# A change to a kernel

A Trainium2 kernel in raw Bass. Each change is traced through the code before it is run; then its result is given, and at the end why.

## The inputs

The reference program's inputs, by name, type and shape:

~~~text
x: float32 [4, 256, 256]
ctx_2048: float32 [4, 256, 256]
mask_BxS2_bk0: bool [4, 256]
L0_attn_Wqkv: float32 [256, 768]
L0_attn_Wo: float32 [256, 256]
L0_ffn_gate_w: float32 [8, 256]
L0_ffn_w1: float32 [8, 176, 256]
L0_ffn_w2: float32 [8, 176, 256]
L0_ffn_w3: float32 [8, 256, 176]
L0_ffn_sw1: float32 [352, 256]
L0_ffn_sw2: float32 [352, 256]
L0_ffn_sw3: float32 [256, 352]
~~~

## The kernel

This version passes the check below. Parts that the changes do not touch are left out, as marked.

~~~python
from contextlib import ExitStack
import concourse.bass as bass
from concourse import mybir
ALU = mybir.AluOpType
ACT = mybir.ActivationFunctionType
AX = mybir.AxisListType
F32 = mybir.dt.float32
F32R = mybir.dt.float32r
BF16 = mybir.dt.bfloat16
FP16 = mybir.dt.float16
U8 = mybir.dt.uint8
P = 128
B, S, C = 4, 256, 256
NT = S // P
KC = C // P
H, DH = 16, 16
PAIRS = H // 2
SLOT = 64
KROWS = 3 * DH
G = 4
NG = H // G
VP = DH + 1
E, I, IS = 8, 176, 352
FT = 14
FE = E * I // P
GT = 512
EPS = 1e-5
NEG = -1e30
def decoder_layer(nc, x, ctx, ctx_t, mask, wqkv, wo, gate, w1, w2, w3, cos, sin, out):
    with ExitStack() as es:
        def sb(name, shape, dt=F32):
            return es.enter_context(nc.sbuf_tensor(name, shape, dt))
        def raw_and_lo(alloc, name, shape):
            with nc.sbuf_tensor(name + "_raw", shape, F32) as raw:
                pass
            return raw, alloc(name + "_lo", shape, F32R)
        attention = ExitStack()
        def sa(name, shape, dt=F32):
            return attention.enter_context(nc.sbuf_tensor(name, shape, dt))
        def sem(name):
            return es.enter_context(nc.semaphore(name))
        comb_dram = nc.dram_tensor("comb_dram", (E, B * S), F32, kind="Internal").ap()
        res = sb("res", [P, B * NT, C])
        gate_raw, gate_lo = raw_and_lo(sb, "gate", [P, KC, E])
        gate_hi = sb("gate_hi", [P, KC, E], F32R)
        w1_raw, w1_lo = raw_and_lo(sb, "w1", [P, KC, FT * P])
        w2_raw, w2_lo = raw_and_lo(sb, "w2", [P, KC, FT * P])
        w2_hi = sb("w2_hi", [P, KC, FT * P], F32R)
        w1_hi = sb("w1_hi", [P, KC, FT * P], F32R)
        cos_t = sb("cos_t", [P, NT, DH // 2])
        sin_t = sb("sin_t", [P, NT, 2, DH // 2])
# ... lines 52 to 110 left out
        attention.close()
        w3_raw, w3_lo = raw_and_lo(sb, "w3", [P, FT, C])
        w3_hi = sb("w3_hi", [P, FT, C], F32R)
        h_s = sb("h_s", [P, 2, GT])
        h_c = sb("h_c", [P, 2, GT])
# ... lines 116 to 118 left out
        bank = [es.enter_context(nc.psum_tensor(f"bank{i}", [P, 512], F32)) for i in range(8)]
# ... lines 120 to 122 left out
        h1_bank, h2_bank = [bank[3], bank[4]], [bank[5], bank[6]]
        def y_tile(t):
            return bank[t // 2][:, t % 2 * C:(t % 2 + 1) * C]
        names = """x_in0 x_in1 x_in2 x_in3 w_in wo_in gate_in w1_in w2_in w3_in tab_in mask_in ctx_in ctxt_in
        const pool_chain dve_chain wqkv_hi_ok wqkv_ok wo_ok gate_ok w1_ok w2_ok w3_ok mask_ok
        qk_ps v_ps rope_ok rot_ok v_hi v_mid
        stk_hi stk_lo st_ps st_ok sm_ps sm_max mt_ps mt_ok shift_ok
        s_ps p_exp p_masked p_hi p_lo o_ps o_ok on_ok ot_ps oh_ok ol_ok wo_ps x1_ok
        ctx_ok xs_ps xs_ok xp_ok xpt_ps xph_ok xpl_ok ro_ps x2_ok
        lg_ps g_ready g_exp_ok comb_ok ct_ps ct_ok ct_out cb_in h_ps1 h_ps2 hs_ok hg_ok hc_ok hhi_ok hlo_ok
        w3_done y_ps y_ok out_done""".split()
        names += [f"{n}{i}" for n in ("ln_mv", "ln_rstd", "ln_xn", "xnt_ps", "xn_hi_ok", "xn_lo_ok") for i in range(3)]
        s = {n: sem(n) for n in names}
        block = es.enter_context(nc.Block())
        def head(g, i):
            return 2 * (G * (g // 2) + i) + g % 2
        def halves(a_hi, a_lo, b_hi, b_lo):
            return ((a_hi, b_hi), (a_hi, b_lo), (a_lo, b_hi))
        UPW = FT * P * KC // 512
        CB = sum(1 for e in range(E) for r in range(e * I, (e + 1) * I) if r == e * I or r % P == 0)
        PERIOD = 36.0
        START = {
            "ln1": 0, "ln1n": 1, "xt": 2, "v": 5, "qk0": 6, "vm": 7, "qk1": 8, "sh0": 9, "tr0": 11, "sh1": 12, "tr1": 14,
            "m0": 17, "m1": 19, "m2": 21, "m3": 23, "m4": 25, "m5": 27, "mt": 29,
            "s0": 33, "s1": 37, "h0": 36.5, "pv0": 41.5, "s2": 42, "h1": 41, "pv1": 46.5, "s3": 47, "h2": 46, "pv2": 51,
            "h3": 51.5, "pv3": 55, "ctx": 44,
            "on": 57, "ot": 60, "wo": 63, "ln2": 66, "ln2n": 68, "t2": 70, "xs": 73, "xc": 76, "pt": 78, "ro": 81,
            "ln3": 84, "ln3n": 86, "t3": 88, "lg": 91, "rk": 93, "ct": 96,
        }
        FFN = 4 * PERIOD + 30.0
        FFN_STEP = 3.9
        def order():
            steps = [(START[n] + PERIOD * b, n, b) for n in START for b in range(B)]
            steps += [(START["s0"] + 4.0 * i, "w12", i) for i in range(2 * UPW)]
            steps += [(START["tr1"] + 2 + PERIOD * (B - 1) + 1.5 * i, "w3", i) for i in range(FT)]
            steps += [(START["pv3"] + PERIOD * (B - 1) + 1, "cb", 0), (FFN + FFN_STEP * FT, "cb", 1)]
            steps += [(FFN + FFN_STEP * m, "ffn", m) for m in range(2 * FT)]
            return [(n, b) for _, n, b in sorted(steps)]
        @block.sync
        def _(sp):
            def load_x(b):
                sp.dma_start(res[:, b * NT:(b + 1) * NT, :],
                             x[b].rearrange("(t p) c -> p t c", p=P)).then_inc(s[f"x_in{b}"], 16)
            def load_ctx(b):
                sp.dma_start(ctx_raw[:], ctx[b].rearrange("(t p) c -> p t c", p=P)).then_inc(s["ctx_in"], 16)
                sp.dma_start(ctxt_raw[:], ctx_t[b].rearrange("(k p) n -> p k n", p=P)).then_inc(s["ctxt_in"], 16)
            def load_comb(g):
                sp.wait_ge(s["ct_out"], 16 * (GT // S) * (g + 1))
                for e in range(E):
                    r = e * I
                    while r < (e + 1) * I:
                        j, p0 = divmod(r, P)
                        n = min(P - p0, (e + 1) * I - r)
                        sp.dma_start(comb_b[p0:p0 + n, j, :],
                                     comb_dram[e:e + 1, g * GT:(g + 1) * GT].broadcast_to([n, GT]))\
                            .then_inc(s["cb_in"], 16)
                        r += n
            load_x(0)
            sp.dma_start(wqkv_raw[:], wqkv.rearrange("(k p) n -> p k n", p=P)).then_inc(s["w_in"], 16)
            sp.dma_start(cos_t[:], cos.rearrange("(t p) i -> p t i", p=P)).then_inc(s["tab_in"], 16)
            sp.dma_start(sin_t[:], sin.rearrange("(t p) a i -> p t a i", p=P)).then_inc(s["tab_in"], 16)
            load_x(1)
            sp.dma_start(wo_raw[:], wo.rearrange("(k p) n -> p k n", p=P)).then_inc(s["wo_in"], 16)
            sp.dma_start(gate_raw[:], gate.rearrange("(k p) n -> p k n", p=P)).then_inc(s["gate_in"], 16)
            sp.dma_start(mask_u8[:], mask[None, :, :].broadcast_to([P, B, S])).then_inc(s["mask_in"], 16)
            for part, b in order():
                if part == "mt":
                    sp.wait_ge(s["mt_ok"], b + 1)
                    for par in range(2):
                        sp.dma_start(q_t[SLOT * par + KROWS:SLOT * par + KROWS + 1, b % 2, :, :].bitcast(F32),
                                     negm_t[PAIRS * par:PAIRS * (par + 1), :, :].bitcast(F32))\
                            .then_inc(s["shift_ok"], 16)
                elif part == "ln1" and b == 0:
                    load_x(2)
                    load_x(3)
                    load_ctx(0)
                    sp.dma_start(w1_raw[:], w1.rearrange("(k p) n -> p k n", p=P)).then_inc(s["w1_in"], 16)
                    sp.dma_start(w2_raw[:], w2.rearrange("(k p) n -> p k n", p=P)).then_inc(s["w2_in"], 16)
                elif part == "ro" and b + 1 < B:
                    sp.wait_ge(s["ro_ps"], NT * (b + 1))
                    load_ctx(b + 1)
                elif part == "ct":
                    sp.wait_ge(s["ct_ok"], b + 1)
                    sp.dma_start(comb_dram[:, b * S:(b + 1) * S], comb_t[:].rearrange("e t p -> e (t p)"))\
                        .then_inc(s["ct_out"], 16)
                elif part == "cb":
                    if b:
                        sp.wait_ge(s["hc_ok"], FT)
                    else:
                        sp.wait_ge(s["s_ps"], 3 * NG * B)
                        sp.wait_ge(s["o_ps"], NG * B)
                    load_comb(b)
                elif part == "w3" and b == 0:
                    sp.wait_ge(s["st_ps"], 4 * NT * B)
                    sp.dma_start(w3_raw[:], w3.rearrange("(f p) c -> p f c", p=P)).then_inc(s["w3_in"], 16)
            for t in range(B * NT):
                sp.wait_ge(s["y_ok"], t + 1)
                sp.dma_start(out[t // NT, (t % NT) * P:(t % NT + 1) * P, :], res[:, t, :]).then_inc(s["out_done"], 16)
            sp.wait_ge(s["out_done"], 16 * B * NT)
        @block.gpsimd
        def _(eng):
            chain = [0]
            def link(ins):
                chain[0] += 1
                ins.then_inc(s["pool_chain"], 1)
                eng.wait_ge(s["pool_chain"], chain[0])
            def split(raw, hi, lo, ok):
                link(eng.tensor_scalar(hi, raw, 1.0, 0.0, ALU.mult, ALU.add))
                eng.tensor_tensor(lo, raw, hi.bitcast(F32), ALU.subtract).then_inc(ok, 1)
            eng.memset(pw[:], -0.5)
            eng.memset(ident_b[:], 0.0)
            eng.memset(causal_b[:], 0.0)
            eng.memset(earlier[:], 1.0)
            link(eng.memset(ident[:], 0.0))
            eng.affine_select(out=ident[:], in_=ident[:], compare_op=ALU.not_equal, fill=1.0, base=0,
                              pattern=[[-1, P]], channel_multiplier=1).then_inc(s["const"], 1)
            def ln_rstd(n, b):
                eng.wait_ge(s[f"ln_mv{n}"], b + 1)
                link(eng.tensor_scalar(vare[:, n, :], mv[:, n, :, 1], EPS, None, ALU.add))
                eng.tensor_tensor(rstd[:, n, :], vare[:, n, :], pw[:], ALU.pow).then_inc(s[f"ln_rstd{n}"], 1)
            def up_weights(i):
                name = ("w1", "w2")[i // UPW]
                raw, hi, lo = ((w1_raw, w1_hi, w1_lo), (w2_raw, w2_hi, w2_lo))[i // UPW]
                if i % UPW == 0:
                    eng.wait_ge(s[name + "_in"], 16)
                raw, hi, lo = (v[:].rearrange("p k n -> p (k n)")[:, i % UPW * 512:(i % UPW + 1) * 512]
                               for v in (raw, hi, lo))
                split(raw, hi, lo, s[name + "_ok"])
            for part, b in order():
                if part == "ln1":
                    ln_rstd(0, b)
                    if b == 0:
                        eng.affine_select(out=ident_b[:], in_=ident_b[:], compare_op=ALU.not_equal, fill=1.0, base=0,
                                          pattern=[[-1, P]], channel_multiplier=1)
# ... lines 257 to 260 left out
                elif part in ("qk0", "qk1"):
                    n = NT * b + int(part[-1])
                    eng.wait_ge(s["rope_ok"], n + 1)
                    if n >= 2:
                        eng.wait_ge(s["stk_hi"], n - 1)
                        eng.wait_ge(s["stk_lo"], n - 1)
                    eng.tensor_tensor(rot[:, n % 2].rearrange("p g (a i) -> p a g i", a=2), rope_c[:], rope_s[:], ALU.add)\
                        .then_inc(s["rot_ok"], 1)
                elif part in ("sh0", "sh1"):
# ... lines 270 to 273 left out
                    eng.tensor_tensor(stk[:, H:2 * H, 2 * DH:3 * DH], rot[:, n % 2, H:2 * H, :],
                                      stk[:, H:2 * H, 0:DH].bitcast(F32), ALU.subtract).then_inc(s["stk_lo"], 1)
                elif part == "m0" and b == 0:
                    eng.wait_ge(s["wo_in"], 16)
                    split(wo_raw[:], wo_hi[:], wo_lo[:], s["wo_ok"])
                    eng.wait_ge(s["gate_in"], 16)
                    split(gate_raw[:], gate_hi[:], gate_lo[:], s["gate_ok"])
                    eng.wait_ge(s["mask_in"], 16)
                    eng.tensor_scalar(mask_add[:], mask_u8[:], -1.0, -NEG, ALU.add, ALU.mult).then_inc(s["mask_ok"], 1)
                elif part in ("s0", "s1", "s2", "s3"):
                    g = int(part[1])
                    n = NG * b + g
                    for i in range(3):
                        eng.wait_ge(s["p_exp"], 3 * n + i + 1)
                        if i < 2:
                            v = prob[:, g % 2, i, :].rearrange("p (h q) -> p h q", h=2)[:, :, 0:P]
                        else:
                            v = prob[:, g % 2, i, :].rearrange("p (h q) -> p h q", h=G)
                        eng.affine_select(out=v, in_=v, compare_op=ALU.is_ge, fill=0.0, base=0,
# ... lines 293 to 301 left out
                elif part == "w3":
                    if b == 0:
                        eng.wait_ge(s["w3_in"], 16)
                    j = (b + FE) % FT
                    split(w3_raw[:, j], w3_hi[:, j], w3_lo[:, j], s["w3_ok"])
                elif part == "ln2":
# ... lines 308 to 311 left out
        def _(act):
            def halves_of(ps):
                return ps[:].rearrange("p (k t) -> p k t", k=KC)
            def xn_hi_copy(n, b, dst):
                act.wait_ge(s[f"xnt_ps{n}"], b + 1)
                act.copy(dst, halves_of(ps_x1 if n == 0 else ps_tail)).then_inc(s[f"xn_hi_ok{n}"], 1)
            for part, b in order():
                if part == "xt":
# ... lines 320 to 342 left out
                elif part in ("tr0", "tr1"):
# ... lines 344 to 347 left out
                    for c in range(4):
                        act.wait_ge(s["st_ps"], 4 * n + c + 1)
                        dst = q_t if c < 2 else k_t
                        act.copy(dst[:, b % 2, 4 * (c % 2):4 * (c % 2) + 4, t * P:(t + 1) * P],
                                 ps_st[c % 2][:].rearrange("p (j q) -> p j q", j=4)).then_inc(s["st_ok"], 1)
# ... lines 353 to 360 left out
                        n = 3 * (NG * b + g) + i
                        act.wait_ge(s["s_ps"], n + 1)
                        if NG * b + g >= 2:
                            act.wait_ge(s["p_lo"], NG * b + g - 1)
                        act.activation(prob[:, g % 2, i, :], ps_s[n % 2][:], ACT.Exp, scale=DH ** -0.5)\
                            .then_inc(s["p_exp"], 1)
                elif part[0] == "h":
                    g = int(part[1])
                    n = NG * b + g
                    act.wait_ge(s["p_masked"], 3 * n + 3)
                    if n >= 2:
                        act.wait_ge(s["o_ps"], n - 1)
                    act.copy(prob_hi[:, g % 2], prob[:, g % 2]).then_inc(s["p_hi"], 1)
                elif part == "ot":
                    act.wait_ge(s["ot_ps"], b + 1)
                    act.copy(tail_hi[:], halves_of(ps_tail)).then_inc(s["oh_ok"], 1)
                elif part == "t2":
                    xn_hi_copy(1, b, tail_hi[:])
                elif part == "xs":
                    act.wait_ge(s["xs_ok"], b + 1)
                    for t in range(NT):
                        act.activation(tail[:, t, :], tail[:, t, :], ACT.Exp, bias=xs_neg[:, t:t + 1],
                                       accum_out=xs_sum[:, t:t + 1]).then_inc(s["xp_ok"], 1)
                elif part == "pt":
                    act.wait_ge(s["xpt_ps"], b + 1)
                    act.copy(tail_hi[:], halves_of(ps_tail)).then_inc(s["xph_ok"], 1)
                elif part == "t3":
                    xn_hi_copy(2, b, x3_hi[:, :, b * S:(b + 1) * S])
                elif part == "lg":
                    act.wait_ge(s["g_ready"], b + 1)
                    act.activation(g_exp[:], g_sub[:], ACT.Exp).then_inc(s["g_exp_ok"], 1)
                elif part == "ct":
                    act.wait_ge(s["ct_ps"], b + 1)
                    if b:
                        act.wait_ge(s["ct_out"], 16 * b)
                    act.copy(comb_t[:], ps_tail[0:E, 0:S].rearrange("e (t q) -> e t q", t=NT)).then_inc(s["ct_ok"], 1)
                elif part == "ffn":
                    m = b
                    act.wait_ge(s["h_ps1"], m + 1)
                    if m >= 2:
                        act.wait_ge(s["hg_ok"], m - 1)
                    act.activation(h_s[:, m % 2], h1_bank[m % 2][:], ACT.Silu).then_inc(s["hs_ok"], 1)
                    act.wait_ge(s["hc_ok"], m + 1)
                    if m >= 2:
                        act.wait_ge(s["w3_done"], m - 1)
                    act.copy(h_hi[:, m % 2], h_c[:, m % 2]).then_inc(s["hhi_ok"], 1)
        @block.vector
        def _(dve):
            chain = [0]
            def link(ins):
                chain[0] += 1
                ins.then_inc(s["dve_chain"], 1)
                dve.wait_ge(s["dve_chain"], chain[0])
            def moments(b, n):
                for t in range(NT):
                    ins = dve.bn_stats(stats[:, n, t, :], res[:, NT * b + t, :])
                link(ins)
                for t in range(NT):
                    ins = dve.bn_aggr(mv[:, n, t, :], stats[:, n, t, :])
                ins.then_inc(s[f"ln_mv{n}"], 1)
            def normalise(b, n):
                dst = tail if n else xn1
                dve.wait_ge(s[f"ln_rstd{n}"], b + 1)
                if n == 0 and b:
                    dve.wait_ge(s["xnt_ps0"], b)
                if n:
                    dve.wait_ge(s["ot_ps" if n == 1 else "xpt_ps"], b + 1)
                for t in range(NT):
                    ins = dve.tensor_scalar(dst[:, t, :], res[:, NT * b + t, :], mv[:, n, t, 0:1],
                                            rstd[:, n, t:t + 1], ALU.subtract, ALU.mult)
                ins.then_inc(s[f"ln_xn{n}"], 1)
            def halves_of(ps):
                return ps[:].rearrange("p (k t) -> p k t", k=KC)
            def xn_lo_sub(n, b, hi, dst):
                dve.wait_ge(s[f"xn_hi_ok{n}"], b + 1)
                dve.tensor_tensor(dst, halves_of(ps_x1 if n == 0 else ps_tail), hi.bitcast(F32), ALU.subtract)\
                    .then_inc(s[f"xn_lo_ok{n}"], 1)
            def maxima(b, f):
                dve.wait_ge(s["sm_ps"], 12 * b + f + 1)
                t, w, j = (0, P, 4 * (f // 2)) if f < 4 else (1, S, 2 * ((f - 4) // 2))
                dve.tensor_reduce(negm[:, t, f % 2, j:j + 512 // w], ps_st[f % 2][:].rearrange("p (j k) -> p j k", k=w),
                                  AX.X, ALU.max, negate=True).then_inc(s["sm_max"], 1)
# ... lines 443 to 446 left out
            for part, b in order():
# ... lines 448 to 467 left out
                elif part in ("qk0", "qk1"):
# ... lines 469 to 481 left out
                    ins.then_inc(s["rope_ok"], 1)
                elif part[0] == "m" and part != "mt":
                    if b and part == "m0":
                        dve.wait_ge(s["mt_ps"], b)
                    for f in range(2):
# ... lines 487 to 509 left out
                elif part == "wo":
                    rb = res[:, NT * b:NT * (b + 1), :]
                    dve.wait_ge(s["wo_ps"], NT * (b + 1))
                    dve.tensor_tensor(rb, ps_tail[:].rearrange("p (t c) -> p t c", t=NT), rb, ALU.add)\
                        .then_inc(s["x1_ok"], 1)
                elif part == "ln2":
# ... lines 516 to 521 left out
                elif part == "xs":
# ... lines 523 to 528 left out
                    for t in range(NT):
                        ins = dve.tensor_tensor_reduce(tail[:, t, :], ps_tail[:, t * S:(t + 1) * S], mask_add[:, b, :],
                                                       C ** -0.5, -3e38, ALU.add, ALU.max, xs_max[:, t:t + 1])
                    link(ins)
                    dve.tensor_scalar(xs_neg[:], xs_max[:], -1.0, None, ALU.mult).then_inc(s["xs_ok"], 1)
# ... lines 534 to 541 left out
                elif part == "ro":
                    dve.wait_ge(s["ro_ps"], NT * (b + 1))
                    for t in range(NT):
                        r1 = res[:, NT * b + t, :]
                        dve.scalar_tensor_tensor(out=r1, in0=ps_tail[:, t * C:(t + 1) * C], scalar=xs_coef[:, t:t + 1],
                                                 in1=r1, op0=ALU.mult, op1=ALU.add).then_inc(s["x2_ok"], 1)
                elif part == "ln3":
                    dve.wait_ge(s["x2_ok"], NT * (b + 1))
                    moments(b, 2)
                elif part == "ln3n":
                    normalise(b, 2)
                elif part == "t3":
                    xn_lo_sub(2, b, x3_hi[:, :, b * S:(b + 1) * S], x3_lo[:, :, b * S:(b + 1) * S])
                elif part == "lg":
                    dve.wait_ge(s["lg_ps"], NT * (b + 1))
                    if b == 0:
                        dve.wait_ge(s["const"], 2)
                    lg = ps_tail[:, 0:NT * E].rearrange("p (t e) -> p t e", t=NT)
                    link(dve.tensor_reduce(g_max[:], lg, AX.X, ALU.max))
                    dve.tensor_tensor(g_sub[:], lg, g_max[:, :, None].broadcast_to([P, NT, E]), ALU.subtract)\
                        .then_inc(s["g_ready"], 1)
                elif part == "rk":
                    dve.wait_ge(s["g_exp_ok"], b + 1)
                    link(dve.tensor_reduce(g_sum[:], g_exp[:], AX.X, ALU.add))
                    link(dve.reciprocal(g_rec[:], g_sum[:]))
                    link(dve.tensor_tensor(g_p[:], g_exp[:], g_rec[:, :, None].broadcast_to([P, NT, E]), ALU.mult))
                    for t in range(NT):
                        one = g_p[:, t, :, None].broadcast_to([P, E, E])
                        other = g_p[:, t, None, :].broadcast_to([P, E, E])
                        dve.tensor_tensor(g_gt[:, t], other, one, ALU.is_gt)
                        ins = dve.tensor_tensor(g_eq[:, t], other, one, ALU.is_equal)
                    link(ins)
                    for t in range(NT):
                        ins = dve.tensor_tensor(g_eq[:, t], g_eq[:, t], earlier[:], ALU.mult)
                    link(ins)
                    link(dve.tensor_tensor(g_gt[:], g_gt[:], g_eq[:], ALU.add))
                    link(dve.tensor_reduce(g_rank[:], g_gt[:], AX.X, ALU.add))
                    dve.scalar_tensor_tensor(out=comb[:], in0=g_rank[:], scalar=2.0, in1=g_p[:], op0=ALU.is_lt,
                                             op1=ALU.mult).then_inc(s["comb_ok"], 1)
                elif part == "ffn":
                    m = b
                    g, n = divmod(m, FT)
                    j = (n + FE) % FT
                    dve.wait_ge(s["hs_ok"], m + 1)
                    dve.wait_ge(s["h_ps2"], m + 1)
                    if m >= 2:
                        dve.wait_ge(s["hlo_ok"], m - 1)
                        dve.wait_ge(s["hhi_ok"], m - 1)
                    ins = dve.tensor_tensor(h_c[:, m % 2], h2_bank[m % 2][:], h_s[:, m % 2], ALU.mult)
                    if j >= FE:
                        ins.then_inc(s["hg_ok"], 1)
                        dve.wait_ge(s["hg_ok"], m + 1)
                        dve.sem_inc(s["hc_ok"], 1)
                    else:
                        ins.then_inc(s["hg_ok"], 1)
                        dve.wait_ge(s["cb_in"], 16 * CB * (g + 1))
                        dve.wait_ge(s["hg_ok"], m + 1)
                        dve.tensor_tensor(h_c[:, m % 2], h_c[:, m % 2], comb_b[:, j, :], ALU.mult)\
                            .then_inc(s["hc_ok"], 1)
                    dve.wait_ge(s["hhi_ok"], m + 1)
                    dve.tensor_tensor(h_lo[:, m % 2], h_c[:, m % 2], h_hi[:, m % 2].bitcast(F32), ALU.subtract)\
                        .then_inc(s["hlo_ok"], 1)
                    if n == FT - 1:
                        for t in range(4):
                            dve.wait_ge(s["y_ps"], 2 * g + t // 2 + 1)
                            dve.tensor_tensor(res[:, 4 * g + t, :], y_tile(t), res[:, 4 * g + t, :], ALU.add)\
                                .then_inc(s["y_ok"], 1)
        @block.tensor
        def _(pe):
            def split_product(dst, lhs_hi, lhs_lo, rhs_hi, rhs_lo, kt=KC):
                for k in range(kt):
                    for i, (a, c) in enumerate(halves(lhs_hi, lhs_lo, rhs_hi, rhs_lo)):
                        ins = pe.matmul(dst, a(k), c(k), start=(k == 0 and i == 0), stop=(k == kt - 1 and i == 2))
                return ins
            def transposes(dst, src):
                for k in range(2):
                    for t in range(NT):
                        ins = pe.transpose(dst[:, k * S + t * P:k * S + (t + 1) * P], src(t, k), ident[:])
                return ins
            def head_rows(tensor, b, h, rows):
                r = SLOT * (h % 2)
                return tensor[r:r + rows, b % 2, h // 2, :]
            def product(dst0, dst1, a_hi, a_lo, w_hi, w_lo, name):
                for t, dst in enumerate((dst0, dst1)):
                    tok = slice(t * P, (t + 1) * P)
                    split_product(dst, lambda k: a_hi[:, k, tok], lambda k: a_lo[:, k, tok],
                                  lambda k: w_hi[:, k, :], lambda k: w_lo[:, k, :]).then_inc(s[name], 1)
            def row_maxima_scores(b, f):
                if f >= 2:
                    pe.wait_ge(s["sm_max"], 12 * b + f - 1)
                t = 0 if f < 4 else 1
                keys = P * (t + 1)
                for i in range(512 // keys):
                    h = 2 * (4 * (f // 2) + i if t == 0 else 2 * ((f - 4) // 2) + i) + f % 2
                    dst = ps_st[f % 2][:, i * keys:(i + 1) * keys]
                    pe.matmul(dst, head_rows(q_t, b, h, KROWS)[:, t * P:(t + 1) * P],
                              head_rows(k_t, b, h, KROWS)[:, 0:keys], start=True, stop=True)
                    ins = pe.matmul(dst[:, t * P:keys], ident_b[:], causal_b[:], start=False, stop=True,
                                    skip_group_check=True)
                ins.then_inc(s["sm_ps"], 1)
            def scores(b, g):
                for i in range(3):
                    n = 3 * (NG * b + g) + i
                    if n >= 2:
                        pe.wait_ge(s["p_exp"], n - 1)
                    k0 = 0 if i < 2 else P
                    for c in range(2 if i < 2 else G):
                        h = head(g, 2 * i + c if i < 2 else c)
                        ins = pe.matmul(ps_s[n % 2][:, c * (S - k0):(c + 1) * (S - k0)],
                                        head_rows(k_t, b, h, KROWS + 1)[:, k0:k0 + P],
                                        head_rows(q_t, b, h, KROWS + 1)[:, k0:S], start=True, stop=True)
                    ins.then_inc(s["s_ps"], 1)
            def values(b, g):
# ... lines 655 to 661 left out
                for t in range(NT):
                    for i in range(G):
                        o = (t * G + i) * 3 * VP
                        parts = [(pr, 0, i // 2, (i % 2) * S + t * P) for pr in (prob_hi, prob_lo)]
                        if t:
                            parts += [(pr, 1, 2, i * P) for pr in (prob_hi, prob_lo)]
                        for m, (pr, kt, blk, q0) in enumerate(parts):
                            ins = pe.matmul(ps_out[:, o:o + 3 * VP], pr[:, g % 2, blk, q0:q0 + P],
                                            v_st[:, b % 2, kt, head(g, i)].rearrange("p a d -> p (a d)"),
                                            start=(m == 0), stop=(m == len(parts) - 1))
                ins.then_inc(s["o_ps"], 1)
            def up(m):
                g, n = divmod(m, FT)
                j = (n + FE) % FT
                if m >= 2:
                    pe.wait_ge(s["hg_ok"], m - 1)
                hid = slice(j * P, (j + 1) * P)
                tok = slice(g * GT, (g + 1) * GT)
                for w_hi, w_lo, bk, name in ((w1_hi, w1_lo, h1_bank, "h_ps1"), (w2_hi, w2_lo, h2_bank, "h_ps2")):
                    split_product(bk[m % 2][:], lambda k: w_hi[:, k, hid], lambda k: w_lo[:, k, hid],
                                  lambda k: x3_hi[:, k, tok], lambda k: x3_lo[:, k, tok]).then_inc(s[name], 1)
            def down(m):
                g, n = divmod(m, FT)
                j = (n + FE) % FT
                pe.wait_ge(s["hlo_ok"], m + 1)
                pe.wait_ge(s["hhi_ok"], m + 1)
                if not g:
                    pe.wait_ge(s["w3_ok"], n + 1)
                for t in range(4):
                    if g and n == 0:
                        pe.wait_ge(s["y_ok"], 2 * (t // 2) + 2)
                    tok = slice(t * P, (t + 1) * P)
                    for i, (a, c) in enumerate(halves(h_hi, h_lo, w3_hi, w3_lo)):
                        ins = pe.matmul(y_tile(t), a[:, m % 2, tok], c[:, j, :],
                                        start=(n == 0 and i == 0 and t % 2 == 0), stop=(n == FT - 1 and i == 2),
                                        skip_group_check=True)
                    if n == FT - 1 and t % 2:
                        ins.then_inc(s["y_ps"], 1)
                if n < FT - 1:
                    ins.then_inc(s["w3_done"], 1)
                else:
                    pe.wait_ge(s["y_ps"], 2 * (g + 1))
                    pe.sem_inc(s["w3_done"], 1)
            out_tiles = [ps_tail[:, t * C:(t + 1) * C] for t in range(NT)]
            pe.wait_ge(s["const"], 1)
            for part, b in order():
                if part == "xt":
                    pe.wait_ge(s["ln_xn0"], b + 1)
                    if b:
                        pe.wait_ge(s["v_mid"], 2 * b - 1)
                    transposes(ps_x1, lambda t, k: xn1[:, t, k * P:(k + 1) * P]).then_inc(s["xnt_ps0"], 1)
                elif part == "v":
                    pe.wait_ge(s["xn_lo_ok0"], b + 1)
                    pe.wait_ge(s["wqkv_ok"], 1)
                    for t in range(NT):
                        tok = slice(t * P, (t + 1) * P)
                        ins = split_product(ps_x1[:, t * C:(t + 1) * C], lambda k: xt_hi[:, k, tok],
                                            lambda k: xt_lo[:, k, tok], lambda k: wqkv_hi[:, k, 2 * C:3 * C],
                                            lambda k: wqkv_lo[:, k, 2 * C:3 * C])
                    ins.then_inc(s["v_ps"], 1)
                elif part in ("qk0", "qk1"):
                    t = int(part[-1])
                    tok = slice(t * P, (t + 1) * P)
                    if NT * b + t:
                        pe.wait_ge(s["rope_ok"], NT * b + t)
                    split_product(ps_qk[:], lambda k: xt_hi[:, k, tok], lambda k: xt_lo[:, k, tok],
                                  lambda k: wqkv_hi[:, k, 0:2 * C], lambda k: wqkv_lo[:, k, 0:2 * C])\
                        .then_inc(s["qk_ps"], 1)
                elif part in ("tr0", "tr1"):
                    n = NT * b + int(part[-1])
                    pe.wait_ge(s["stk_lo"], n + 1)
                    if b and part == "tr0":
                        pe.wait_ge(s["mt_ok"], b)
                        pe.wait_ge(s["sm_max"], 12 * b)
                    for c in range(4):
                        if 4 * n + c >= 2:
                            pe.wait_ge(s["st_ok"], 4 * n + c - 1)
                        for j in range(4):
                            h = 8 * c + 2 * j
                            ins = pe.transpose(ps_st[c % 2][:, j * P:(j + 1) * P],
                                               stk[:, h:h + 2, :].bitcast(F32).rearrange("p h r -> p (h r)"), ident[:])
                        ins.then_inc(s["st_ps"], 1)
                elif part[0] == "m" and part != "mt":
                    if part == "m0":
                        pe.wait_ge(s["st_ok"], 4 * NT * (b + 1))
# ... lines 747 to 757 left out
                    if part == "s0":
                        pe.wait_ge(s["shift_ok"], 32 * (b + 1))
                    scores(b, int(part[-1]))
                elif part[:2] == "pv":
                    values(b, int(part[-1]))
                elif part in ("ot", "t2", "pt", "t3"):
                    ready, n, done = {"ot": ("on_ok", 1, "ot_ps"), "t2": ("ln_xn1", 1, "xnt_ps1"),
                                      "pt": ("xp_ok", NT, "xpt_ps"), "t3": ("ln_xn2", 1, "xnt_ps2")}[part]
                    pe.wait_ge(s[ready], n * (b + 1))
                    if b and part == "ot":
                        pe.wait_ge(s["ct_ok"], b)
                    transposes(ps_tail, lambda t, k: tail[:, t, k * P:(k + 1) * P]).then_inc(s[done], 1)
                elif part == "wo":
                    pe.wait_ge(s["ol_ok"], b + 1)
                    pe.wait_ge(s["wo_ok"], 1)
                    product(*out_tiles, tail_hi, tail_lo, wo_hi, wo_lo, "wo_ps")
                elif part == "xs":
                    pe.wait_ge(s["xn_lo_ok1"], b + 1)
                    pe.wait_ge(s["ctx_ok"], 2 * (b + 1))
                    product(*out_tiles, tail_hi, tail_lo, ctxt_hi, ctxt_lo, "xs_ps")
                elif part == "ro":
                    pe.wait_ge(s["xpl_ok"], b + 1)
                    product(*out_tiles, tail_hi, tail_lo, ctx_hi, ctx_lo, "ro_ps")
                elif part == "lg":
                    pe.wait_ge(s["xn_lo_ok2"], b + 1)
                    pe.wait_ge(s["gate_ok"], 1)
                    for t in range(NT):
                        tok = slice((NT * b + t) * P, (NT * b + t + 1) * P)
                        split_product(ps_tail[:, t * E:(t + 1) * E], lambda k: x3_hi[:, k, tok],
                                      lambda k: x3_lo[:, k, tok], lambda k: gate_hi[:, k, :],
                                      lambda k: gate_lo[:, k, :]).then_inc(s["lg_ps"], 1)
                elif part == "ct":
                    pe.wait_ge(s["comb_ok"], b + 1)
                    for t in range(NT):
                        ins = pe.transpose(ps_tail[0:E, t * P:(t + 1) * P], comb[:, t, :], ident[:])
                    ins.then_inc(s["ct_ps"], 1)
                elif part == "ffn":
                    m = b
                    g, n = divmod(m, FT)
                    if m == 0:
                        pe.wait_ge(s["w1_ok"], UPW)
                        pe.wait_ge(s["w2_ok"], UPW)
                        pe.wait_ge(s["mt_ok"], B)
                        pe.wait_ge(s["p_exp"], 3 * NG * B)
                        pe.wait_ge(s["xn_lo_ok2"], GT // S)
                    if m == FT:
                        pe.wait_ge(s["xn_lo_ok2"], B)
                    up(m)
                    if m:
                        down(m - 1)
                    if m == 2 * FT - 1:
                        down(m)
def reduce_parts(dve, o_sum, ps_out, g, s):
    for t in range(NT):
        w = G * 3 * VP
        dve.tensor_reduce(o_sum[:, t].rearrange("p (j r) d -> p j r d", r=2)[:, G * (g // 2):G * (g // 2) + G, g % 2, :],
                          ps_out[:, t * w:(t + 1) * w].rearrange("p (h a d) -> p h d a", h=G, a=3), AX.X, ALU.add)\
            .then_inc(s["o_ok"], 1)
def kernel(**inputs):
    import numpy as np
    import concourse.bacc as bacc
    from concourse.bass_utils import run_bass_kernel_spmd
    a = {k: np.asarray(v) for k, v in inputs.items()}
    order = np.arange(C).reshape(H, DH // 2, 2).transpose(2, 0, 1).reshape(2, -1)
    columns = np.concatenate([order[0], C + order[0], order[1], C + order[1], 2 * C + np.arange(C)])
    hidden = FT * P
    def up(w, shared):
        return np.concatenate([w.reshape(E * I, C), shared, np.zeros((hidden - E * I - IS, C), w.dtype)]).T
    w3 = a["L0_ffn_w3"]
    down = np.concatenate([w3.transpose(0, 2, 1).reshape(E * I, C), a["L0_ffn_sw3"].T,
                           np.zeros((hidden - E * I - IS, C), w3.dtype)])
    inv = (1.0 / np.float32(10000.0) ** (2.0 * np.arange(DH // 2, dtype=np.float32) / DH)).astype(np.float32)
    angle = np.outer(np.arange(S, dtype=np.float32), inv).astype(np.float32)
    arrays = {
        "x": a["x"], "ctx": a["ctx_2048"], "ctx_t": a["ctx_2048"].transpose(0, 2, 1), "mask": a["mask_BxS2_bk0"],
        "wqkv": a["L0_attn_Wqkv"][:, columns], "wo": a["L0_attn_Wo"], "gate": a["L0_ffn_gate_w"].T,
        "w1": up(a["L0_ffn_w1"], a["L0_ffn_sw1"]), "w2": up(a["L0_ffn_w2"], a["L0_ffn_sw2"]), "w3": down,
        "cos": np.cos(angle), "sin": np.stack([-np.sin(angle), np.sin(angle)], axis=1),
    }
    arrays = {k: np.ascontiguousarray(v) for k, v in arrays.items()}
    nc = bacc.Bacc("TRN2", target_bir_lowering=False, num_devices=1)
    args = [nc.dram_tensor(k, v.shape, mybir.dt.from_np(v.dtype), kind="ExternalInput").ap() for k, v in arrays.items()]
    out = nc.dram_tensor("out", (B, S, C), F32, kind="ExternalOutput").ap()
    decoder_layer(nc, *args, out)
    r = run_bass_kernel_spmd(nc, [arrays], core_ids=[0])
    return r.results[0]["out"]
~~~

## The check

Each version is built for the chip and then run in the instruction-level simulator with its race detector on. The run must end, and the outputs must be finite and agree with the reference within bounds. A version can fail by a data race, a semaphore race, a deadlock, NaN or inf, wrong values, a read of memory that it has not written, or a refusal by the build. The simulator fills memory that was never written with NaN and refuses most reads of bytes that still belong to an earlier tile.

## Change 1, to the kernel above

~~~diff
--- before.py
+++ after.py
@@ -156,7 +156,9 @@
             steps += [(START["s0"] + 4.0 * i, "w12", i) for i in range(2 * UPW)]
             steps += [(START["tr1"] + 2 + PERIOD * (B - 1) + 1.5 * i, "w3", i) for i in range(FT)]
             steps += [(START["pv3"] + PERIOD * (B - 1) + 1, "cb", 0), (FFN + FFN_STEP * FT, "cb", 1)]
-            steps += [(FFN + FFN_STEP * m, "ffn", m) for m in range(2 * FT)]
+            steps += [(FFN + FFN_STEP * m, "up", m) for m in range(2 * FT)]
+            steps += [(FFN + FFN_STEP * (m + 1.5), "dn", m) for m in range(2 * FT)]
+            steps += [(FFN + FFN_STEP * (FT * (g + 1) + 2), "y", g) for g in range(2)]
             return [(n, b) for _, n, b in sorted(steps)]
         @block.sync
         def _(sp):
@@ -212,12 +214,14 @@
                         sp.wait_ge(s["s_ps"], 3 * NG * B)
                         sp.wait_ge(s["o_ps"], NG * B)
                     load_comb(b)
+                elif part == "y":
+                    for t in range(4 * b, 4 * b + 4):
+                        sp.wait_ge(s["y_ok"], t + 1)
+                        sp.dma_start(out[t // NT, (t % NT) * P:(t % NT + 1) * P, :], res[:, t, :])\
+                            .then_inc(s["out_done"], 16)
                 elif part == "w3" and b == 0:
                     sp.wait_ge(s["st_ps"], 4 * NT * B)
                     sp.dma_start(w3_raw[:], w3.rearrange("(f p) c -> p f c", p=P)).then_inc(s["w3_in"], 16)
-            for t in range(B * NT):
-                sp.wait_ge(s["y_ok"], t + 1)
-                sp.dma_start(out[t // NT, (t % NT) * P:(t % NT + 1) * P, :], res[:, t, :]).then_inc(s["out_done"], 16)
             sp.wait_ge(s["out_done"], 16 * B * NT)
         @block.gpsimd
         def _(eng):
@@ -394,12 +398,14 @@
                     if b:
                         act.wait_ge(s["ct_out"], 16 * b)
                     act.copy(comb_t[:], ps_tail[0:E, 0:S].rearrange("e (t q) -> e t q", t=NT)).then_inc(s["ct_ok"], 1)
-                elif part == "ffn":
+                elif part == "up":
                     m = b
                     act.wait_ge(s["h_ps1"], m + 1)
                     if m >= 2:
                         act.wait_ge(s["hg_ok"], m - 1)
                     act.activation(h_s[:, m % 2], h1_bank[m % 2][:], ACT.Silu).then_inc(s["hs_ok"], 1)
+                elif part == "dn":
+                    m = b
                     act.wait_ge(s["hc_ok"], m + 1)
                     if m >= 2:
                         act.wait_ge(s["w3_done"], m - 1)
@@ -578,7 +584,7 @@
                     link(dve.tensor_reduce(g_rank[:], g_gt[:], AX.X, ALU.add))
                     dve.scalar_tensor_tensor(out=comb[:], in0=g_rank[:], scalar=2.0, in1=g_p[:], op0=ALU.is_lt,
                                              op1=ALU.mult).then_inc(s["comb_ok"], 1)
-                elif part == "ffn":
+                elif part == "up":
                     m = b
                     g, n = divmod(m, FT)
                     j = (n + FE) % FT
@@ -598,14 +604,19 @@
                         dve.wait_ge(s["hg_ok"], m + 1)
                         dve.tensor_tensor(h_c[:, m % 2], h_c[:, m % 2], comb_b[:, j, :], ALU.mult)\
                             .then_inc(s["hc_ok"], 1)
+                elif part == "dn":
+                    m = b
                     dve.wait_ge(s["hhi_ok"], m + 1)
                     dve.tensor_tensor(h_lo[:, m % 2], h_c[:, m % 2], h_hi[:, m % 2].bitcast(F32), ALU.subtract)\
                         .then_inc(s["hlo_ok"], 1)
-                    if n == FT - 1:
-                        for t in range(4):
-                            dve.wait_ge(s["y_ps"], 2 * g + t // 2 + 1)
-                            dve.tensor_tensor(res[:, 4 * g + t, :], y_tile(t), res[:, 4 * g + t, :], ALU.add)\
-                                .then_inc(s["y_ok"], 1)
+                elif part == "y":
+                    for t in range(4):
+                        if t < 2:
+                            dve.wait_ge(s["y_ps"], b + 1)
+                        else:
+                            dve.wait_ge(s["w3_done"], FT * (b + 1))
+                        dve.tensor_tensor(res[:, 4 * b + t, :], y_tile(t), res[:, 4 * b + t, :], ALU.add)\
+                            .then_inc(s["y_ok"], 1)
         @block.tensor
         def _(pe):
             def split_product(dst, lhs_hi, lhs_lo, rhs_hi, rhs_lo, kt=KC):
@@ -695,13 +706,9 @@
                         ins = pe.matmul(y_tile(t), a[:, m % 2, tok], c[:, j, :],
                                         start=(n == 0 and i == 0 and t % 2 == 0), stop=(n == FT - 1 and i == 2),
                                         skip_group_check=True)
-                    if n == FT - 1 and t % 2:
+                    if n == FT - 1 and t == 1:
                         ins.then_inc(s["y_ps"], 1)
-                if n < FT - 1:
-                    ins.then_inc(s["w3_done"], 1)
-                else:
-                    pe.wait_ge(s["y_ps"], 2 * (g + 1))
-                    pe.sem_inc(s["w3_done"], 1)
+                ins.then_inc(s["w3_done"], 1)
             out_tiles = [ps_tail[:, t * C:(t + 1) * C] for t in range(NT)]
             pe.wait_ge(s["const"], 1)
             for part, b in order():
@@ -791,7 +798,7 @@
                     for t in range(NT):
                         ins = pe.transpose(ps_tail[0:E, t * P:(t + 1) * P], comb[:, t, :], ident[:])
                     ins.then_inc(s["ct_ps"], 1)
-                elif part == "ffn":
+                elif part == "up":
                     m = b
                     g, n = divmod(m, FT)
                     if m == 0:
@@ -803,10 +810,8 @@
                     if m == FT:
                         pe.wait_ge(s["xn_lo_ok2"], B)
                     up(m)
-                    if m:
-                        down(m - 1)
-                    if m == 2 * FT - 1:
-                        down(m)
+                elif part == "dn":
+                    down(b)
 def reduce_parts(dve, o_sum, ps_out, g, s):
     for t in range(NT):
         w = G * 3 * VP
~~~

### Trace

1. The hunks, in order.
- `order()`: "ffn" becomes "up" at `FFN + FFN_STEP * m`, "dn" at `m + 1.5`, and "y" at `FT * (g + 1) + 2`.
- sync: the output DMAs of `res` move into part "y", waiting on `y_ok`; the final `out_done` wait stays.
- scalar: Silu into `h_s` stays in "up"; the `h_hi` copy moves to "dn".
- vector, first hunk: the products into `h_c` belong to "up".
- vector, second hunk: `h_lo` moves to "dn" and the adds of `y_tile(t)` (banks 0 to 3) into `res` move to "y", waiting on `y_ps` or `w3_done`.
- tensor, `down`: `y_ps` is incremented only at t == 1 of the last n; `w3_done` comes from the last matmul of each trip.
- tensor, parts: `up(m)` in "up", `down(b)` in "dn".

2. The new order is worked out in units of `FFN_STEP` after `FFN`. First trips: up0 (0), up1 (1), dn0 (1.5), up2 (2), dn1 (2.5), up3 (3). Middle: up13 (13), dn12 (13.5), cb1 (14), up14 (14), dn13 (14.5), up15 (15), dn14 (15.5), then position 16, then dn15 (16.5). End: up27 (27), dn26 (27.5), dn27 (28.5), y1 (30). At 14, "cb" sorts before "up".
 At position 16 two entries meet: up16, and y0 with FT * 1 + 2 = 16. Both keys evaluate `FFN + FFN_STEP * 16`, the same float, so the tuple comparison goes to the name, and "up" < "y". Every engine therefore sees dn14, up16, y0, dn15.

3. Do the first trips keep `h_c`, `h_s`, `h_hi` and `h_lo` safe? At up2, VectorE overwrites `h_c[:, 0]` after `hlo_ok` >= 1 and `hhi_ok` >= 1, both supplied by dn0, which precedes up2 in every queue. ScalarE overwrites `h_s[:, 0]` after `hg_ok` >= 1, which is the completed product that read it. At dn2, `act.wait_ge(s["w3_done"], m - 1)` needs 1, given by dn0's last matmul; VectorE's write of `h_lo` follows `hhi_ok` >= 3, which follows that wait. PE's up2 needs `hg_ok` >= 1, from VectorE's up0. Every wait here is met by the same part on another engine or by an earlier part, and slots 0 and 1 are protected.

4. Can `hc_ok` be met by the wrong increment? At m = 13, j = (13 + 11) % 14 = 10 < FE, so a tensor_tensor increments it. At m = 14, j = 11, so `dve.sem_inc(s["hc_ok"], 1)` is used, and up14 now precedes the `hhi_ok` >= 14 wait of dn13. The sequencer increment follows `dve.wait_ge(s["hg_ok"], m + 1)`, which needs the m = 14 product to complete. That product sits behind the m = 13 multiply on VectorE, whose queue the Trainium skill's tensor engine page calls strict FIFO. A held-back increment 14 would require that FIFO to complete out of order, so this is at most a weaker proof than before. The chained waits for m = 2 to 3 go the same way.

5. Does the `comb_b` reload stay ordered? The sync queue's "cb" 1 waits `hc_ok` >= 14; the fourteenth increment is the m = 13 multiply, the last reader of the first half. The next reader is m = 17 (j = 0), waiting `cb_in` >= 16 * CB * 2. It closes on those counts.

6. Is the group boundary passable? On PE, dn14 is `down(14)`: g, n = 1, 0. For t = 0, `if g and n == 0: pe.wait_ge(s["y_ok"], 2 * (t // 2) + 2)` needs `y_ok` >= 2. `y_ok` is now incremented only by VectorE in part "y". For y0 those are `res[:, 0]` to `res[:, 3]`, taking it from 0 to 4.
 VectorE reaches y0 only after its up16. There, `dve.wait_ge(s["hs_ok"], m + 1)` and `dve.wait_ge(s["h_ps2"], m + 1)` need 17.

7. Who provides 17? `h_ps2` is incremented once per `up(m)` on PE, so after up15 it stands at 16. The seventeenth comes from up16, which PE issues after dn14. `hs_ok` 17 likewise needs ScalarE's up16, which waits `h_ps1` >= 17, also from PE's up16.
 So PE stands in dn14 waiting for `y_ok` 2; VectorE stands in up16 waiting for `hs_ok` 17, and behind it y0 would give `y_ok`; PE's up16 lies behind dn14. The cycle is closed.

8. Could anything release it? VectorE gets as far as up16: dn13 needs `hhi_ok` 14, from ScalarE after `hc_ok` 14 and `w3_done` 12; dn14 needs `hhi_ok` 15 after `hc_ok` 15 and `w3_done` 13. Those are met, and `down(13)` brings `w3_done` to 14. There is no other increment of `y_ok` in the printed diff or code, and semaphore waits in one engine's stream are taken in program order. In the old version the adds came within VectorE's m = 13 trip, ahead of its m = 14 trip, so they did not depend on a later `up`.

9. The remaining places. In y0, t = 0 and 1 read bank 0 after `y_ps`, whose matmul is the last writer of that bank for the group; t = 2 and 3 read bank 1 after `w3_done` >= 14, whose increment rides on the t = 3 matmul. TensorE completes matmuls in program order by the Trainium skill's tensor engine page, so the adds are ordered after the writes. At y1 the values are `y_ps` 2 and `w3_done` 28, the totals of 2 groups and 28 trips. On the sync queue, y0 waits `y_ok` 1 to 4 and y1 waits 5 to 8, so all eight DMAs match the final 16 * 8. No new operand type, engine or buffer appears.

10. Several branches are left out, but the visible PE and VectorE lines suffice for the cycle. The hang depends on no timing: the tie at position 16 is exact and the name decides it. The order of `hc_ok` in step 4 rests on FIFO completion and is the only weaker rival, a semaphore race. The forecast is that the first group runs through `down(13)`, and then TensorE in dn14 and VectorE in up16 wait for each other for ever.

Verdict before the run: it deadlocks (chance of passing: 3 in 100).

### Result

The version deadlocked.

~~~text
DeadlockException: Deadlock detected!
simulate(): machine quiescent with 40 timeline(s) still parked — deadlock:
  core 0 I-139: parked on SemWait { wait: SyncWait { sync_type: semaphore, id: 179, ant_name: Some("y_ok"), wait_mode: sem_ge_imm, wait_value: Some(1), wait_reg: None }, receive_overhead_ns: 0 }
  core 0 I-1796: parked on SemWait { wait: SyncWait { sync_type: semaphore, id: 172, ant_name: Some("hs_ok"), wait_mode: sem_ge_imm, wait_value: Some(17), wait_reg: None }, receive_overhead_ns: 11 }
  core 0 I-3906: parked on SemWait { wait: SyncWait { sync_type: semaphore, id: 179, ant_name: Some("y_ok"), wait_mode: sem_ge_imm, wait_value: Some(2), wait_reg: None }, receive_overhead_ns: 29 }
~~~

## Trying a fix

Steps 2, 6 and 7 found it: `hs_ok` 17 is VectorE's wait in up16, `y_ok` 2 TensorE's in dn14 and `y_ok` 1 sync's in y0. The other 37 timelines are not printed. The repair must put y0 before up16; moving its key suffices.

~~~diff
--- before.py
+++ after.py
@@ -159,5 +159,5 @@
             steps += [(FFN + FFN_STEP * m, "up", m) for m in range(2 * FT)]
             steps += [(FFN + FFN_STEP * (m + 1.5), "dn", m) for m in range(2 * FT)]
-            steps += [(FFN + FFN_STEP * (FT * (g + 1) + 2), "y", g) for g in range(2)]
+            steps += [(FFN + FFN_STEP * (FT * (g + 1) + 1.25), "y", g) for g in range(2)]
             return [(n, b) for _, n, b in sorted(steps)]
         @block.sync
~~~

The order becomes dn13, up15, y0, dn14, up16 and, at the end, dn27, y1, with no tie. VectorE's y0 then needs only `y_ps` 1 and `w3_done` 14 from `down(13)`, and its up15 needs only TensorE's up15, ahead of dn14. The remaining risk is a semaphore race, chiefly `hc_ok` 15 from `dve.sem_inc` against the wait for 14; completion in queue order should cover it, so a pass is likely. Chance of passing: 88 in 100.

The patched version passed the check.

The run confirms that an earlier y0 ends the hang and that no race appears; the patched version was not run on a chip. It cures the fault, but VectorE's dn14 subtraction and up16 product no longer precede y0: `h_lo` of dn14 now queues behind the adds. "must put y0 before up16" is too strong: issuing TensorE's up16 ahead of dn14 would also break the cycle. In the forecast, up15 "needs only TensorE's up15" is false: `hs_ok` 16, `hlo_ok` 14 and `hhi_ok` 14 are needed too.

## Why change 1 failed

An engine takes the waits of its own stream in program order, so an increment queued behind a wait cannot help to meet that wait. Before the change, the adds sat in VectorE's m = 13 trip, ahead of its m = 14 trip.

A chip would be harmed too (not run): the waits cannot be met on any schedule, and the Trainium skill's hang guide lists an unsatisfiable set of waits as a cause of hangs.

The trace in hindsight. The trace's forecast of a deadlock was right. Steps 6 and 7 decided it and hold.

Step 1 is false: "banks 0 to 3". `y_tile(t)` is `bank[t // 2]`, so t = 0 to 3 uses banks 0 and 1, as step 9 says.

Step 4 is false where it says "The chained waits for m = 2 to 3 go the same way": j is 13 at m = 2 and 0 at m = 3, so the `sem_inc` comes first and the multiply second, the reverse of m = 13 to 14.

The doubt about `hc_ok` at 13 to 14 is settled for the checker: the patched version keeps that order and passed.

Step 8 is false where it says that the old adds "did not depend on a later `up`": they waited for `y_ps` from `down(13)`, which TensorE issued after `up(14)`. What they did not need was VectorE's own m = 14 trip.

No deciding step rested on a left-out line.

To carry over. When a loop body is split into separately scheduled parts, place them in the order the sort gives, ties included, and check on each engine that the part raising a semaphore does not sit behind a part that needs work queued after that semaphore's waiter.
